# A change to a kernel

A Trainium2 kernel in raw Bass. Each change is traced through the code before it is run; then its result is given, and at the end why.

## The inputs

The reference program's inputs, by name, type and shape:

~~~text
x: float32 [16, 256, 512]
ctx_512: float32 [16, 256, 128]
L0_attn_Wq: float32 [3, 512, 512]
L0_attn_Wk: float32 [3, 512, 512]
L0_attn_Wv: float32 [3, 512, 512]
L0_attn_fc_w: float32 [512, 512]
L0_attn_fc_b: float32 [512]
L0_xattn_Wq: float32 [512, 512]
L0_xattn_Wkv_expand: float32 [1024, 128]
L0_xattn_Wout: float32 [512, 512]
L0_ffn_gate_w: float32 [64, 512]
L0_ffn_w_gate: float32 [64, 512, 352]
L0_ffn_w_up: float32 [64, 512, 352]
L0_ffn_w_down: float32 [64, 352, 512]
L0_ffn_sh_gate: float32 [704, 512]
L0_ffn_sh_up: float32 [704, 512]
L0_ffn_sh_down: float32 [512, 704]
~~~

## The kernel

This version passes the check below. Parts that the changes do not touch are left out, as marked.

~~~python
import math
from contextlib import ExitStack
import concourse.bass as bass
from concourse import mybir
F32 = mybir.dt.float32
F16 = mybir.dt.float16
U32 = mybir.dt.uint32
ALU = mybir.AluOpType
ACT = mybir.ActivationFunctionType
AX = mybir.AxisListType
P = 128
B, N, E = 16, 256, 512
T = B * N
H = 3
NH, HD, L = 16, 32, 128
NX, F, TOPK, CAP = 64, 352, 6, 128
FS = 2 * F
EC = E // P
NB = N // P
FC = 3
F_START = [0, P, F - P]
SC6 = 6
S_START = [0, P, 2 * P, 3 * P, 4 * P, FS - P]
EPS = 1e-5
W_SCALE = 64.0
SLOTS = NX * CAP
DUMMY = T
NO_SLOT = 16384.0
PASSES = [(0, 0), (0, 1), (1, 0)]
class Memory:
    def __init__(self, nc, stack):
        self.nc, self.stack = nc, stack
    def sb(self, name, shape, dt):
        return self.stack.enter_context(self.nc.sbuf_tensor(name, shape, dt))
    def ps(self, name, shape, dt):
        return self.stack.enter_context(self.nc.psum_tensor(name, shape, dt))
    def sem(self, name):
        return self.nc.alloc_semaphore(name)
def own_wait(eng, taken):
    eng.sem_inc(taken, 1)
def inverse_root(dve, link, out, variance, tmp):
    v, bits, t = tmp[:, 0], tmp[:, 1], tmp[:, 2]
    link(dve.tensor_scalar(v, variance, EPS, None, ALU.add))
    link(dve.tensor_scalar(bits.bitcast(U32), v.bitcast(U32), 1, None, ALU.logical_shift_right))
    link(dve.tensor_scalar(out.bitcast(U32), bits.bitcast(U32), -1.0, float(0x5F3759DF), ALU.mult, ALU.add))
    for _ in range(3):
        link(dve.tensor_tensor(t, out, out, ALU.mult))
        link(dve.scalar_tensor_tensor(t, t, -0.5, v, ALU.mult, ALU.mult))
        link(dve.scalar_tensor_tensor(out, t, 1.5, out, ALU.add, ALU.mult))
def build(nc, x, xT, ctxT, wq, wk, wv, fcT, fcb, xwqT, wkvT, woutT, gateT, w_gate, w_up, w_down,
          sgT, suT, sdT, out):
    x2_d = nc.dram_tensor("x2_rows", (T + CAP, E), F32).ap()
    x2T_d = nc.dram_tensor("x2_transposed", (T // P, P, 2 * EC * P), F16).ap()
    table_d = nc.dram_tensor("slot_table", (SLOTS, 2), U32).ap()
    moe_d = nc.dram_tensor("expert_sums", (T + CAP, E), F32).ap()
    with ExitStack() as outer:
# ... lines 57 to 64 left out
        with ExitStack() as s:
            mem = Memory(nc, s)
            w = dict(
                A=mem.sb("A_split", [P, 2, H, EC, E], F16),
                M=mem.sb("M_split", [P, 2, H, EC, E], F16),
# ... lines 70 to 93 left out
def prepare(nc, mem, ident, w, z_cols, wq, wk, wv, fcT, fcb, xwqT, wkvT, woutT, gateT):
    NSTAGE = 4
# ... lines 96 to 105 left out
    def rows(a):
        return a.rearrange("(c p) n -> p c n", p=P)
# ... lines 108 to 117 left out
    def operands_split(kind, h):
        return 2 + 3 * h if kind == "M" else 4 + 3 * h
# ... lines 120 to 127 left out
    def at(n):
        src, dst, cols = items[n]
        st = stage[:, n % NSTAGE, 0:cols]
        return st.rearrange("p (c n) -> p c n", c=src.shape[1]), dst
    with nc.Block() as block:
        @block.sync
        def _(sp):
            for n in range(len(items)):
                if n >= NSTAGE:
                    sp.wait_ge(low, n - NSTAGE + 1)
                sp.dma_start(at(n)[0], items[n][0]).then_inc(staged[n % NSTAGE], 16)
            sp.dma_start(w["bias"][:, :], fcb.rearrange("(a n) -> a n", a=1).broadcast_to([P, E]))\
              .then_inc(bias_in, 16)
            sp.wait_ge(bias_in, 16)
        @block.gpsimd
        def _(pool):
            step = mem.sem("pool_const_step")
            done = [0]
            def then_wait(ins):
                ins.then_inc(step, 1)
                done[0] += 1
                pool.wait_ge(step, done[0])
            then_wait(pool.memset(ident[:, :], 0.0))
            pool.affine_select(out=ident[:, :], in_=ident[:, :], compare_op=ALU.not_equal, fill=1.0,
                               base=0, pattern=[[-1, P]], channel_multiplier=1).then_inc(const, 1)
            pool.memset(w["zeros"][:, :], 0.0).then_inc(const, 1)
            then_wait(pool.memset(w["causal"][:, :], 0.0))
            pool.affine_select(out=w["causal"][:, P:N], in_=w["causal"][:, P:N], compare_op=ALU.is_ge,
                               fill=-1e30, base=0, pattern=[[-1, P]], channel_multiplier=1)\
                .then_inc(const, 1)
            then_wait(pool.memset(w["pick"][:, :, :], 0.0))
            for r in range(4):
                then_wait(pool.affine_select(
                    out=w["pick"][:, :, :], in_=w["pick"][:, :, :], compare_op=ALU.not_equal, fill=-1.0,
                    base=-32 * r, pattern=[[-1, EC], [0, P]], channel_multiplier=1))
            pool.memset(w["ones"][:, :], 1.0).then_inc(const, 1)
            then_wait(pool.memset(w["before"][:, :], 0.0))
            pool.affine_select(out=w["before"][:, :], in_=w["before"][:, :], compare_op=ALU.is_ge,
                               fill=1.0, base=0, pattern=[[-1, P]], channel_multiplier=1).then_inc(const, 1)
            pool.iota(w["iota"][:, :], pattern=[[1, NX]], base=0, channel_multiplier=0,
                      allow_small_or_imprecise_dtypes=True).then_inc(const, 1)
            pool.iota(w["first"][:, :], pattern=[[CAP, NX]], base=0, channel_multiplier=0,
                      allow_small_or_imprecise_dtypes=True).then_inc(const, 1)
            pool.iota(w["token"][:, :], pattern=[[P, NB]], base=0, channel_multiplier=1,
                      allow_small_or_imprecise_dtypes=True).then_inc(const, 1)
            then_wait(pool.iota(empty_id[:, :], pattern=[[0, NX]], base=DUMMY, channel_multiplier=1,
                                allow_small_or_imprecise_dtypes=True))
            then_wait(pool.memset(w["empty"][:, :, :].bitcast(F32), 0.0))
# ... lines 176 to 179 left out
            def split(n):
                act.wait_ge(staged[n % NSTAGE], 16 * (n // NSTAGE + 1))
                src, dst = at(n)
                act.activation(dst(0), src, ACT.Copy, scale=W_SCALE).then_inc(high, 1)
# ... lines 184 to 198 left out
            def split(n):
                dve.wait_ge(high, n + 1)
                src, dst = at(n)
                dve.scalar_tensor_tensor(dst(1), src, W_SCALE, dst(0), ALU.mult, ALU.subtract)\
                   .then_inc(low, 1)
            n = 0
            for j, (kind, h, c) in enumerate(folds):
                while n < min(len(items), operands_split(kind, h) + (c + 1) // 2):
                    split(n)
                    n += 1
                dve.wait_ge(fold_high, j + 1)
                dve.scalar_tensor_tensor(w[kind][:, 1, h, c, :], bank[j % 4][:, :], 1.0 / W_SCALE ** 2,
                                         w[kind][:, 0, h, c, :], ALU.mult, ALU.subtract)\
                   .then_inc(fold_low, 1)
            while n < len(items):
                split(n)
                n += 1
            dve.wait_ge(low, len(items))
            dve.wait_ge(fold_low, len(folds))
        @block.tensor
        def _(pe):
            for j, (kind, h, c) in enumerate(folds):
                pe.wait_ge(low, operands_split(kind, h))
                if j >= 4:
                    pe.wait_ge(fold_low, j - 3)
                left = (vs if kind == "M" else qs)
                right = fs if kind == "M" else ks
                k = 0
                for d in range(EC):
                    for a, b in PASSES:
                        moving = right[:, b, d, :] if kind == "M" else right[:, b, h, d, :]
                        last = pe.matmul(bank[j % 4][:, :], left[:, a, h, d, c * P:(c + 1) * P], moving,
                                         start=(k == 0), stop=(k == 3 * EC - 1))
                        k += 1
                last.then_inc(folded, 1)
BODY = [
    ("Y", 0, 0), ("TX", 0, 0), ("TX", 1, 0), ("Y", 0, 1), ("R", 0, 0), ("V", 0, 0), ("T", 0, 0),
    ("T", 1, 0), ("V", 0, 1), ("Q", 0, 0), ("Q", 1, 0), ("K", 0, 0), ("K", 1, 0), ("CT", 0, 0),
    ("C", 0, 0), ("C", 1, 0), ("RM", 0, 0), ("S", 0, 0), ("S", 0, 1), ("M", 0, 0), ("S1", 0, 0),
    ("Y", 1, 0), ("M", 1, 0), ("Y", 1, 1), ("M", 2, 0), ("V", 1, 0), ("M", 3, 0), ("V", 1, 1),
    ("MT", 0, 0), ("MT", 1, 0), ("S2", 0, 0), ("S", 1, 0), ("S", 1, 1), ("RS", 0, 0), ("ST", 0, 0),
    ("S1", 1, 0), ("Y", 2, 0), ("ST", 1, 0), ("P", 0, 0), ("S2", 1, 0), ("Y", 2, 1), ("ST", 2, 0),
    ("AV", 0, 0), ("P", 1, 0), ("V", 2, 0), ("ST", 3, 0), ("OM", 0, 0), ("AV", 1, 0), ("P", 2, 0),
    ("OM", 1, 0), ("S", 2, 0), ("S", 2, 1), ("S1", 2, 0), ("AV", 2, 0), ("P", 3, 0), ("OM", 2, 0),
    ("AV", 3, 0), ("V", 2, 1), ("OM", 3, 0), ("OUT", 0, 0), ("OUT", 1, 0), ("S2", 2, 0),
    ("LN2", 0, 0), ("O", 0, 0), ("O", 1, 0), ("LN1", 0, 0),
]
A_STEPS = {"Y", "V", "S", "S1", "S2", "O", "LN1"}
X_READER = [s for s in BODY if s[0] in ("Y", "V", "S")][-1]
C_STEPS = {"TX", "R", "RM", "CT", "RS"}
RING_STEPS = {"Y", "V", "S", "O", "T", "Q", "K", "C", "MT", "AV", "OUT", "TX", "R", "CT"}
SPLIT_STEPS = {"Y", "V", "T", "Q", "K", "C", "TX"}
RING = 4
RING_A, RING_B, RING_C = 20, 16, 4
LINKS_A, LINKS_B, LINKS_C = 20, 18, 12
def done_before(i, per_a, per_b=0, per_c=0):
    if isinstance(i, int):
        return per_a * min(i, B) + per_b * min(max(i - 1, 0), B) + per_c * min(max(i - 2, 0), B)
    return i * (per_a + per_b + per_c) - (per_b + 2 * per_c)
def attend(nc, mem, ident, w, spare, x, xT, ctxT, x2_d, x2T_d, table_d, moe_d):
    x_in = mem.sb("x_in", [P, NB, E], F32)
    xT_in = mem.sb("xT_in", [P, EC, N], F32)
    c_in = mem.sb("ctx_in", [P, N], F32)
    xb = mem.sb("x_plus_bias", [P, NB, E], F32)
    xs = mem.sb("xT_split", [P, 2, EC, N], F16)
    cs = mem.sb("ctx_split", [P, 2, N], F16)
    e32 = mem.sb("exp_scores", [P, NB, N], F32)
    ws = mem.sb("weights_split", [P, 2, H, NB, N], F16)
    srow = mem.sb("score_rows", [P, NB, 4], F32)
    pre = mem.sb("pre_norm", [P, NB, E], F32)
    stats = mem.sb("stats", [P, NB, 6], F32)
    mv = mem.sb("mean_var", [P, NB, 2], F32)
    rstd = mem.sb("rstd", [P, NB], F32)
    root_tmp = mem.sb("root_tmp", [P, 3, NB], F32)
    x1 = mem.sb("x1", [P, NB, E], F32)
    x1s = mem.sb("x1T_split", [P, 2, EC, N], F16)
    q = mem.sb("q_split", [P, 2, EC, N], F16)
    k = mem.sb("k_split", [P, 2, EC, N], F16)
    cv = mem.sb("cv_split", [P, 2, NB, E], F16)
    mx = mem.sb("maxima", [P, NB, P], F32)
    mT = mem.sb("maxima_T", [P, N], F16)
    at_col = [0]
    def spare_cols(n):
        at_col[0] += n
        return spare[:, at_col[0] - n:at_col[0]]
    p32 = spare_cols(2 * 4 * (N + P)).rearrange("p (s r n) -> p s r n", s=2, r=4)
    ps = spare_cols(2 * 4 * (N + P)).bitcast(F16).rearrange("p (s a r n) -> p s a r n", s=2, a=2, r=4)
    v = spare_cols(H * NB * E).bitcast(F16).rearrange("p (a h t n) -> p a h t n", a=2, h=H, t=NB)
# ... lines 287 to 313 left out
    full = mem.sem("ring_full")
    high = mem.sem("ring_high_half")
    free = mem.sem("ring_free")
# ... lines 317 to 322 left out
    quad_max = mem.sem("quad_max")
    pexp = mem.sem("quad_exp")
    pmask = mem.sem("causal_masked")
    phigh = mem.sem("p_high_half")
    pready = mem.sem("p_ready")
    ohigh = mem.sem("cross_out_high")
    oready = mem.sem("cross_out_ready")
    x2_stored, x2T_stored = mem.sem("x2_stored"), mem.sem("x2T_stored")
    filled, slots_empty = mem.sem("dram_filled"), mem.sem("slots_empty")
    rmax, rexp = mem.sem("router_max"), mem.sem("router_exp")
# ... lines 333 to 336 left out
    dve_step = mem.sem("dve_step")
    xfer = mem.sem("pool_high_half")
    taken = mem.sem("waits_taken")
    FULL = lambda steps: {s: n for n, s in enumerate(x for x in steps if x[0] in RING_STEPS)}
    SPLIT = lambda steps: {s: n for n, s in enumerate(x for x in steps if x[0] in SPLIT_STEPS)}
    class Body:
        def __init__(self, i):
            self.i = i
            self.a = not (isinstance(i, int) and i >= B)
            self.b = not (isinstance(i, int) and not 1 <= i <= B)
            self.c = not (isinstance(i, int) and i < 2)
            self.steps = [s for s in BODY if
                          (self.a if s[0] in A_STEPS else self.c if s[0] in C_STEPS else self.b)]
            self.ring, self.split = FULL(self.steps), SPLIT(self.steps)
        def is_(self, i):
            return isinstance(self.i, int) and self.i == i
        def job(self, *step):
            return done_before(self.i, RING_A, RING_B, RING_C) + (self.ring[step] + 1)
        def last_job(self, *step):
            steps = [s for s in BODY if s in FULL(BODY) and (s[0] in A_STEPS or not self.is_(1))]
            after = len(steps) - 1 - steps.index(step)
            return done_before(self.i, RING_A, RING_B, RING_C) - after
        def high(self, *step):
            return done_before(self.i, 12, 8, 2) + (self.split[step] + 1)
        def n(self, per_a, per_b, per_c, extra):
            return done_before(self.i, per_a, per_b, per_c) + extra
        def bank(self, *step):
            return bank[self.ring[step] % RING]
        def reuse(self, eng, *step):
            j = self.ring[step]
            if not (self.is_(0) and j < RING):
                eng.wait_ge(free, done_before(self.i, RING_A, RING_B, RING_C) + (j - RING + 1))
    def bodies(eng, emit):
        emit(Body(0))
        emit(Body(1))
        with eng.Fori(2, B) as i:
            emit(Body(i))
        emit(Body(B))
        emit(Body(B + 1))
    x_d = x.rearrange("(t p) e -> p t e", p=P)
    xT_d = xT.rearrange("(c p) t -> p c t", p=P)
    with nc.Block() as block:
        @block.sync
        def _(sp):
            def fills():
                sp.dma_start(table_d.rearrange("(e p) c -> p e c", p=CAP), w["empty"][:, :, :])\
                  .then_inc(slots_empty, 16)
                n = 0
                for r in range(0, T, 2 * P):
                    sp.dma_start(moe_d[r:r + 2 * P, :].rearrange("(p r) n -> p (r n)", r=2), w["zeros"][:, :])\
                      .then_inc(filled, 16)
                    n += 1
                for d in (moe_d, x2_d):
                    sp.dma_start(d[T:T + CAP, :], w["zeros"][:, 0:E]).then_inc(filled, 16)
                    n += 1
                return n
            filling = [0]
            def emit(b):
                i = b.i
                if b.a:
                    if not b.is_(0):
                        sp.wait_ge(xT_split, b.n(1, 0, 0, 0))
                    sp.dma_start(xT_in[:, :, :], xT_d[:, :, bass.ds(i * N, N)]).then_inc(xT_loaded, 16)
                if b.b:
                    if not b.is_(1):
                        sp.wait_ge(ctx_split_, b.n(0, 1, 0, 0))
                    sp.dma_start(c_in[:, :], ctxT[:, bass.ds((i - 1) * N, N)]).then_inc(ctx_loaded, 16)
                if b.a:
                    if not b.is_(0):
                        sp.wait_ge(xb_ready, b.n(1, 0, 0, 0))
                    sp.dma_start(x_in[:, :, :], x_d[:, bass.ds(i * NB, NB), :]).then_inc(x_loaded, 16)
                if b.c:
                    sp.wait_ge(ln2, b.n(0, 0, 1, 1))
                    sp.dma_start(x2_d[bass.ds((i - 2) * N, N), :].rearrange("(t p) e -> p t e", p=P),
                                 x2[:, :, :]).then_inc(x2_stored, 16)
                    sp.wait_ge(free, b.job("TX", 1, 0))
                    sp.dma_start(x2T_d[bass.ds((i - 2) * NB, NB), :, :].rearrange("t p n -> p t n"),
                                 x2s[:, :, :, :, :].rearrange("p t a c n -> p t (a c n)"))\
                      .then_inc(x2T_stored, 16)
                if b.is_(0):
                    filling[0] = fills()
            sp.sem_inc(x2T_stored, 1)
            bodies(sp, emit)
            sp.wait_ge(x2_stored, 16 * B)
            sp.wait_ge(x2T_stored, 16 * B + 1)
            sp.wait_ge(filled, 16 * filling[0])
        @block.gpsimd
        def _(pool):
            def emit(b):
                if b.a:
                    pool.wait_ge(xT_loaded, b.n(16, 0, 0, 16))
                    if not b.is_(0):
                        pool.wait_ge(full, b.last_job(*X_READER))
                    own_wait(pool, taken)
                    pool.tensor_copy(xs[:, 0, :, :], xT_in[:, :, :]).then_inc(xfer, 1)
                    pool.wait_ge(xfer, b.n(1, 1, 0, 1))
                    pool.tensor_tensor(xs[:, 1, :, :], xT_in[:, :, :], xs[:, 0, :, :], ALU.subtract)\
                        .then_inc(xT_split, 1)
                if b.b:
                    pool.wait_ge(ctx_loaded, b.n(0, 16, 0, 16))
                    if not b.is_(1):
                        pool.wait_ge(full, b.last_job("C", 1, 0))
                    own_wait(pool, taken)
                    pool.tensor_copy(cs[:, 0, :], c_in[:, :]).then_inc(xfer, 1)
                    pool.wait_ge(xfer, b.n(1, 1, 0, 2 if b.a else 1))
                    pool.tensor_tensor(cs[:, 1, :], c_in[:, :], cs[:, 0, :], ALU.subtract)\
                        .then_inc(ctx_split_, 1)
                if b.a:
                    pool.wait_ge(x_loaded, b.n(16, 0, 0, 16))
                    if not b.is_(0):
                        pool.wait_ge(ln1, b.n(1, 0, 0, 0))
                    for t in range(NB):
                        last = pool.tensor_tensor(xb[:, t, :], x_in[:, t, :], w["bias"][:, :], ALU.add)
                    last.then_inc(xb_ready, 1)
                if b.c:
                    pool.wait_ge(rec_ready, b.n(0, 0, 1, 1))
                    own_wait(pool, taken)
                    for tb in range(NB):
                        for c in range(TOPK):
                            pool.indirect_dma_start(
                                table_d, bass.IndirectOffsetOnAxis(ap=sloti[:, tb, c:c + 1], axis=0),
                                rec[:, tb, c, :], None, bounds_check=SLOTS - 1, oob_is_err=False)\
                                .then_inc(scattered, 16)
                if b.b:
                    for g in range(EC):
                        pool.wait_ge(pexp, b.n(0, 4, 0, g + 1))
                        own_wait(pool, taken)
                        pool.affine_select(
                            out=p32[:, g % 2, :, 0:2 * P], in_=p32[:, g % 2, :, 0:2 * P],
                            compare_op=ALU.is_ge, fill=0.0, base=0, pattern=[[0, 4], [0, 2], [1, P]],
                            channel_multiplier=-1).then_inc(pmask, 1)
                if b.is_(0):
                    pool.wait_ge(slots_empty, 16)
                    pool.sem_inc(rec_used, 1)
                if b.c:
                    pool.wait_ge(scattered, 16 * NB * TOPK * b.n(0, 0, 1, 1))
                    pool.sem_inc(rec_used, 1)
            bodies(pool, emit)
            pool.wait_ge(scattered, 16 * NB * TOPK * B)
        @block.tensor
        def _(pe):
            def product(out_, left, right, chunks, inc=None):
                n = 0
                for c in range(chunks):
                    for a, b in PASSES:
                        last = pe.matmul(out_, left(a, c), right(b, c), start=(n == 0),
                                         stop=(n == 3 * chunks - 1))
                        n += 1
                return last
            def emit(b):
                for s in b.steps:
                    name, g, h = s
                    if s in b.ring:
                        b.reuse(pe, *s)
                        o = b.bank(*s)
                    if name == "Y":
                        if h == 0 and g == 0:
                            pe.wait_ge(xT_split, b.n(1, 0, 0, 1))
                        for l in range(2):
                            f = 2 * h + l
                            last = product(o[:, l * N:(l + 1) * N],
                                           lambda a, c: w["A"][:, a, g, c, f * P:(f + 1) * P],
                                           lambda a, c: xs[:, a, c, :], EC)
                    elif name == "V":
# ... lines 501 to 506 left out
                    elif name == "O":
                        pe.wait_ge(free, b.job("V", H - 1, 1))
                        pe.wait_ge(wready, b.n(H, 0, 0, H))
                        last = product(o[:, :],
                                       lambda a, c: ws[:, a, c // NB, c % NB, g * P:(g + 1) * P],
                                       lambda a, c: v[:, a, c // NB, c % NB, :], H * NB)
                    elif name in ("T", "TX"):
                        src = x1 if name == "T" else x2
                        pe.wait_ge(ln1 if name == "T" else ln2, b.n(0, 1, 0, 1) if name == "T" else b.n(0, 0, 1, 1))
# ... lines 516 to 538 left out
                    elif name == "M":
                        if g == 0:
                            pe.wait_ge(free, b.job("K", 1, 0))
                            if not b.is_(1):
                                pe.wait_ge(pexp, b.n(0, 4, 0, 0))
                        else:
                            pe.wait_ge(quad_max, b.n(0, 4, 0, g))
# ... lines 546 to 550 left out
                        last.then_inc(quad_full, 1)
                    elif name == "MT":
                        pe.wait_ge(quad_max, b.n(0, 4, 0, 4))
                        last = pe.transpose(o[:, 0:P], mx[:, g, :], ident[:, :])
                    elif name == "ST":
                        if g == 0:
                            pe.wait_ge(free, b.job("MT", 1, 0))
                        else:
                            pe.wait_ge(pexp, b.n(0, 4, 0, g))
                        for lo, hi, k0, q0 in ((0, P, P, P), (P, P + N, 0, 0)):
                            for n, (a, c) in enumerate(PASSES):
# ... lines 562 to 569 left out
                        last.then_inc(quad_full, 1)
                    elif name == "AV":
                        pe.wait_ge(pready, b.n(0, 4, 0, g + 1))
                        if g == 0:
# ... lines 574 to 585 left out
                        for kb, q0, lo in ((0, 0, P), (1, P, 0)):
                            for c in range(2):
# ... lines 588 to 593 left out
                                n += 1
                    elif name == "OUT":
                        pe.wait_ge(oready, b.n(0, 4, 0, 4))
                        last = product(o[:, :], lambda a, c: os_[:, a, c, g * P:(g + 1) * P],
                                       lambda a, c: w["wout"][:, a, c, :], EC)
                    elif name == "R":
                        pe.wait_ge(free, b.job("TX", 1, 0))
                        for t in range(NB):
                            last = product(o[:, t * NX:(t + 1) * NX],
                                           lambda a, c: x2s[:, t, a, c, :],
                                           lambda a, c: w["gate"][:, a, c, :], EC)
                    elif name == "CT":
                        pe.wait_ge(chosen_ready, b.n(0, 0, 1, 1))
                        pe.matmul(o[:, 0:NX], w["before"][:, :], chosen[:, 0, :], start=True, stop=False)
# ... lines 608 to 630 left out
        SC = 1.0 / math.sqrt(E)
        @block.scalar
        def _(act):
            def emit(b):
                for s in b.steps:
                    name, g, h = s
                    if s in b.split:
                        act.wait_ge(full, b.job(*s))
                        if name == "TX" and g == 0:
                            act.wait_ge(x2T_stored, b.n(0, 0, 16, 1))
                        src, half, scale = halves(name, g, h, b.bank(*s))
                        act.activation(half(0), src, ACT.Copy, scale=scale).then_inc(high, 1)
                    elif name == "S":
                        act.wait_ge(smax, b.n(2 * H, 0, 0, 2 * g + h + 1))
                        if not (b.is_(0) and g == 0):
                            act.wait_ge(wready, b.n(H, 0, 0, g))
                        act.activation(e32[:, h, :], b.bank(*s)[:, 0:N], ACT.Exp, scale=SC,
                                       bias=srow[:, h, 1:2], accum_out=srow[:, h, 2:3]).then_inc(sexp, 1)
                    elif name == "S1":
                        for t in range(NB):
                            act.wait_ge(free, b.job("S", g, t))
                            act.activation(ws[:, 0, g, t, :], e32[:, t, :], ACT.Copy,
                                           scale=srow[:, t, 3:4]).then_inc(whigh, 1)
                    elif name == "ST":
                        act.wait_ge(quad_full, b.n(0, 8, 0, 4 + g + 1))
                        if not (b.is_(1) and g < 2):
                            act.wait_ge(pready, b.n(0, 4, 0, g - 1))
                        act.activation(p32[:, g % 2, :, :], quad[:, :, 0:N + P], ACT.Exp).then_inc(pexp, 1)
                    elif name == "P":
                        act.wait_ge(pmask, b.n(0, 4, 0, g + 1))
                        if g >= 2:
                            act.wait_ge(full, b.job("AV", g - 2, 0))
                        act.activation(ps[:, g % 2, 0, :, :], p32[:, g % 2, :, :], ACT.Copy).then_inc(phigh, 1)
                    elif name == "OM":
                        act.wait_ge(free, b.job("AV", g, 0))
                        act.activation(os_[:, 0, g, :], o32[:, g % 2, :], ACT.Copy).then_inc(ohigh, 1)
                    elif name == "RM":
                        act.wait_ge(rmax, b.n(0, 0, 1, 1))
                        for t in range(NB):
# ... lines 670 to 675 left out
        def _(dve):
# ... lines 677 to 680 left out
            def emit(b):
                links[0] = 0
                def link(ins):
                    ins.then_inc(dve_step, 1)
                    links[0] += 1
                    dve.wait_ge(dve_step, done_before(b.i, LINKS_A, LINKS_B, LINKS_C) + (1 + links[0]))
                def norm(pre, dst, done):
                    for t in range(NB):
                        last = dve.bn_stats(stats[:, t, :], pre[:, t, :])
                    link(last)
                    own_wait(dve, taken)
                    for t in range(NB):
                        last = dve.bn_aggr(mv[:, t, :], stats[:, t, :])
                    link(last)
                    inverse_root(dve, link, rstd[:, :], mv[:, :, 1], root_tmp)
                    for t in range(NB):
                        last = dve.tensor_scalar(dst[:, t, :], pre[:, t, :], mv[:, t, 0:1], rstd[:, t:t + 1],
                                                 ALU.subtract, ALU.mult)
                    last.then_inc(done, 1)
                for s in b.steps:
                    name, g, h = s
                    o = b.bank(*s) if s in b.ring else None
                    if s in b.split:
                        dve.wait_ge(high, b.high(*s))
                        src, half, scale = halves(name, g, h, o)
                        if name == "TX":
                            for t in range(NB):
                                last = dve.scalar_tensor_tensor(half(1)[:, t], src[:, t], scale,
# ... lines 709 to 713 left out
                    elif name == "S":
                        dve.wait_ge(full, b.job(*s))
                        link(dve.reduce_max(srow[:, h, 0:1], o[:, 0:N], axis=AX.X))
                        dve.tensor_scalar(srow[:, h, 1:2], srow[:, h, 0:1], -SC, None, ALU.mult)\
                           .then_inc(smax, 1)
                    elif name == "S1":
                        for t in range(NB):
                            dve.wait_ge(sexp, b.n(2 * H, 0, 0, 2 * g + t + 1))
                            dve.reciprocal(srow[:, t, 3:4], srow[:, t, 2:3]).then_inc(free, 1)
                    elif name == "S2":
                        dve.wait_ge(whigh, b.n(2 * H, 0, 0, 2 * g + 2))
                        for t in range(NB):
# ... lines 726 to 728 left out
                    elif name == "O":
# ... lines 730 to 732 left out
                        dve.scalar_tensor_tensor(pre[:, g, :], o[:, :], 1.0 / H, xb[:, g, :],
                                                 ALU.mult, ALU.add).then_inc(free, 1)
                    elif name == "LN1":
                        dve.wait_ge(free, b.job("O", 1, 0))
                        norm(pre, x1, ln1)
                    elif name == "M":
                        dve.wait_ge(quad_full, b.n(0, 8, 0, g + 1))
                        own_wait(dve, taken)
                        for qb, lo, n in ((0, 0, P), (1, P, N)):
                            for r in range(4):
                                last = dve.tensor_tensor_reduce(
                                    out=quad[:, r, lo:lo + n], in0=quad[:, r, lo:lo + n],
                                    in1=w["causal"][:, N - n:N], scale=1.0, scalar=-3e38,
                                    op0=ALU.add, op1=ALU.max, accum_out=mx[:, qb, 32 * r + g:32 * r + g + 1])
                        last.then_inc(quad_max, 1)
                    elif name == "MT":
                        dve.wait_ge(full, b.job(*s))
                        dve.tensor_copy(mT[:, g * P:(g + 1) * P], o[:, 0:P]).then_inc(free, 1)
                    elif name == "P":
                        dve.wait_ge(phigh, b.n(0, 4, 0, g + 1))
                        dve.tensor_tensor(ps[:, g % 2, 1, :, :], p32[:, g % 2, :, :], ps[:, g % 2, 0, :, :],
                                          ALU.subtract).then_inc(pready, 1)
                    elif name == "AV":
                        dve.wait_ge(full, b.job(*s))
                        link(dve.reciprocal(rden[:, :], o[:, N:2 * N]))
                        dve.tensor_tensor(o32[:, g % 2, :], o[:, 0:N], rden[:, :], ALU.mult)\
                           .then_inc(free, 1)
                    elif name == "OM":
                        dve.wait_ge(ohigh, b.n(0, 4, 0, g + 1))
                        dve.tensor_tensor(os_[:, 1, g, :], o32[:, g % 2, :], os_[:, 0, g, :], ALU.subtract)\
                           .then_inc(oready, 1)
                    elif name == "OUT":
                        dve.wait_ge(full, b.job(*s))
                        dve.scalar_tensor_tensor(pre2[:, g, :], o[:, :], 1.0 / W_SCALE, x1[:, g, :],
                                                 ALU.mult, ALU.add).then_inc(free, 1)
                    elif name == "LN2":
                        dve.wait_ge(free, b.job("OUT", 1, 0))
                        if not b.is_(1):
                            dve.wait_ge(x2_stored, b.n(0, 16, 0, 0))
                        norm(pre2, x2, ln2)
                    elif name == "R":
                        dve.wait_ge(full, b.job(*s))
                        dve.tensor_copy(lg[:, :, :], o[:, 0:NB * NX].rearrange("p (t n) -> p t n", t=NB))\
                           .then_inc(free, 1)
                        dve.wait_ge(free, b.job(*s))
                        own_wait(dve, taken)
                        for t in range(NB):
                            last = dve.max(top[:, t, :], lg[:, t, :])
                        link(last)
                        dve.tensor_scalar(rrow[:, :, 0:1], top[:, :, 0:1], -1.0 / W_SCALE, None, ALU.mult)\
                           .then_inc(rmax, 1)
                        for t in range(NB):
                            last = dve.max_index(topi[:, t, :], top[:, t, :], lg[:, t, :])
                        link(last)
                        link(dve.tensor_copy(topf[:, :, :], topi[:, :, :]))
                        for t in range(NB):
                            last = dve.tensor_tensor(
                                hot[:, t, :, :], w["iota"][:, :].unsqueeze(1).to_broadcast([P, TOPK, NX]),
                                topf[:, t, 0:TOPK].unsqueeze(2).to_broadcast([P, TOPK, NX]), ALU.is_equal)
                        link(last)
                        for t in range(NB):
                            with nc.allow_low_precision(reason="the sum is 0 or 1"):
                                last = dve.tensor_reduce(
                                    chosen[:, t, :], hot[:, t, :, :].rearrange("p k e -> p e k"),
                                    axis=AX.X, op=ALU.add)
                        last.then_inc(chosen_ready, 1)
                    elif name == "RM":
                        dve.wait_ge(rec_used, b.n(0, 0, 1, 1))
                        dve.wait_ge(rexp, b.n(0, 0, 2 * NB, 2 * NB))
                        link(dve.reciprocal(rrow[:, :, 2:3], rrow[:, :, 1:2]))
                        for t in range(NB):
                            dve.tensor_scalar(rec[:, t, :, 1].bitcast(F32), etop[:, t, 0:TOPK], rrow[:, t, 2:3],
# ... lines 805 to 807 left out
                        link(dve.tensor_scalar(w["token"][:, :], w["token"][:, :], float(N), None, ALU.add))
                    elif name == "CT":
                        dve.wait_ge(full, b.job(*s))
                        count = o[:, 0:NB * NX].rearrange("p (t n) -> p t n", t=NB)
                        dve.tensor_scalar(over[:, :, :], count, float(CAP), NO_SLOT, ALU.is_ge, ALU.mult)
                        dve.tensor_tensor(slot[:, :, :], count,
                                          w["first"][:, :].unsqueeze(1).to_broadcast([P, NB, NX]),
                                          ALU.add).then_inc(free, 1)
                        link(dve.tensor_tensor(total[:, :], total[:, :], chosen[:, 0, :], ALU.add))
                        link(dve.tensor_tensor(total[:, :], total[:, :], chosen[:, 1, :], ALU.add))
                    elif name == "RS":
                        dve.wait_ge(free, b.job("CT", 0, 0))
                        link(dve.tensor_tensor(slot[:, :, :], slot[:, :, :], over[:, :, :], ALU.add))
                        for t in range(NB):
# ... lines 822 to 826 left out
                        dve.tensor_copy(sloti[:, :, :], slotk[:, :, :]).then_inc(rec_ready, 1)
                assert links[0] == LINKS_A * b.a + LINKS_B * b.b + LINKS_C * b.c, (links[0], b.a, b.b, b.c)
            bodies(dve, emit)
MOE = [
# ... lines 831 to 834 left out
MOE_JOBS = {s: n for n, s in enumerate(x for x in MOE if not x[0].startswith("W"))}
MOE_BANK = [n % 8 for n in range(16)] + [3]
MOE_SPLITS = [s for s in MOE if s[0] in ("X", "HT", "SHT")]
MOE_GATES = [s for s in MOE if s[0] in ("G", "SG")]
MOE_UPS = [s for s in MOE if s[0] in ("U", "SU")]
MOE_WEIGHTS = [s for s in MOE if s[0].startswith("W")]
def experts(nc, mem, ident, z, w_gate, w_up, w_down, x2_d, x2T_d, table_d, moe_d, shared_stage,
            sgT, suT, sdT):
    BODIES = T // P
    NJ = len(MOE_JOBS)
    HALF = FS // 2
    assert NX == 2 * BODIES and HALF <= 512 and len(MOE_BANK) == NJ
    shared = dict(SG=mem.sb("shared_gate", [P, 2, EC, FS], F16), SU=mem.sb("shared_up", [P, 2, EC, FS], F16),
                  SD=mem.sb("shared_down", [P, 2, SC6, E], F16))
    wf = dict(WG=mem.sb("gate_in", [P, 2, EC * F], F32), WU=mem.sb("up_in", [P, 2, EC * F], F32),
              WD=mem.sb("down_in", [P, 2, FC * E], F32))
    wh = dict(WG=mem.sb("w_gate_split", [P, 2, 2, EC * F], F16), WU=mem.sb("w_up_split", [P, 2, 2, EC * F], F16),
              WD=mem.sb("w_down_split", [P, 2, 2, FC * E], F16))
# ... lines 853 to 877 left out
    full, high, free = mem.sem("moe_full"), mem.sem("moe_high"), mem.sem("moe_free")
    silu = mem.sem("silu_ready")
    prod = mem.sem("hidden_ready")
    added = mem.sem("expert_added")
    taken = mem.sem("waits_taken_3")
    def count(order, i, step):
        return i * len(order) + (order.index(step) + 1)
    def job(i, *step):
        return i * NJ + (MOE_JOBS[step] + 1)
    def bank_of(step):
        return banks[MOE_BANK[MOE_JOBS[step]]]
    def reuse(eng, i, step, first):
        j = MOE_JOBS[step]
        earlier = [n for n in range(j) if MOE_BANK[n] == MOE_BANK[j]]
        if earlier:
            eng.wait_ge(free, i * NJ + (earlier[-1] + 1))
        elif not first:
            before = max(n for n in range(NJ) if MOE_BANK[n] == MOE_BANK[j])
            eng.wait_ge(free, i * NJ + (before + 1 - NJ))
    def bodies(eng, emit):
        emit(0, True)
        with eng.Fori(1, BODIES) as i:
            emit(i, False)
    with nc.Block() as block:
        @block.sync
        def _(sp):
            sp.dma_start(records[:, :, :], table_d.rearrange("(e p) c -> p e c", p=CAP)).then_inc(records_in, 16)
            def emit(i, first):
# ... lines 906 to 909 left out
                for s in range(2):
# ... lines 911 to 917 left out
                    for k, a in (("WG", w_gate), ("WU", w_up)):
                        if not first:
                            sp.wait_ge(w_low, count(MOE_WEIGHTS, i - 1, (k, s)))
                        sp.dma_start(wf[k][:, s, :],
                                     a[bass.ds(e, 1), :, :].rearrange("o (p c) f -> p (o c f)", c=EC))\
                          .then_inc(w_in[k, s], 16)
                    if s == 0:
                        if not first:
                            sp.wait_ge(full, job(i - 1, "SU", 1))
                        sp.dma_start(x2t[:, :, :, :].rearrange("p a c n -> p (a c n)"),
# ... lines 928 to 936 left out
                    sp.dma_start(down[FC * P - F:P, FC - 1, :],
                                 w_down[bass.ds(e, 1), (FC - 1) * P:F, :].rearrange("o p n -> p (o n)"))\
                      .then_inc(w_in["WD", s], 16)
                if not first:
                    sp.wait_ge(free, job(i - 1, "SD", 0))
                sp.dma_start(x2n[:, :], x2_d[bass.ds(i * P, P), :]).then_inc(x2n_in, 16)
            bodies(sp, emit)
        @block.gpsimd
        def _(pool):
            def gather(i, first):
                for s in range(2):
                    if not first:
                        pool.wait_ge(gathered[s], 16 * i)
                        pool.wait_ge(full, job(i - 1, "X", s))
                        own_wait(pool, taken)
                    pool.tensor_copy(gi[:, s, :], records[:, bass.ds(2 * i + s, 1), 0]).then_inc(index_ready, 1)
                    pool.wait_ge(index_ready, (4 * i - 2 if not first else 0) + (s + 1))
                    own_wait(pool, taken)
                    pool.indirect_dma_start(xg[:, s, :], None, x2_d,
                                            bass.IndirectOffsetOnAxis(ap=gi[:, s, :], axis=0),
                                            bounds_check=T + CAP - 1).then_inc(gathered[s], 16)
            def add(i, first, gathers_after):
                for s in range(2):
                    pool.wait_ge(free, job(i, "D", s))
                    if not (first and s == 0):
                        pool.wait_ge(added, 32 * i + 16 * s)
                    own_wait(pool, taken)
                    pool.tensor_copy(si[:, s, :], records[:, bass.ds(2 * i + s, 1), 0]).then_inc(index_ready, 1)
                    pool.wait_ge(index_ready, 4 * i + (2 + gathers_after + s + 1))
                    own_wait(pool, taken)
                    pool.indirect_dma_start(moe_d, bass.IndirectOffsetOnAxis(ap=si[:, s, :], axis=0),
                                            d32[:, s, :], None, bounds_check=T + CAP - 1,
                                            compute_op=ALU.add).then_inc(added, 16)
# ... lines 970 to 979 left out
        def _(pe):
            def product(out_, left, right, chunks):
                n = 0
                for c in range(chunks):
                    for a, b in PASSES:
                        last = pe.matmul(out_, left(a, c), right(b, c), start=(n == 0),
                                         stop=(n == 3 * chunks - 1))
                        n += 1
                return last
            def emit(i, first):
                for step in MOE:
                    name, s = step
                    if step not in MOE_JOBS:
                        continue
                    reuse(pe, i, step, first)
# ... lines 995 to 1037 left out
        def halves(step):
            name, s = step
            if name == "X":
                return EC * P, lambda a: xgs[:, s, a, :, :].rearrange("p c n -> p (c n)")
            if name == "HT":
                return FC * P, lambda a: hs[:, s, a, :, :].rearrange("p f n -> p (f n)")
            return FC * P, lambda a: shs[:, a, FC * s:FC * (s + 1), :].rearrange("p f n -> p (f n)")
        def silu_of(name, s):
            return silu32[:, s, :] if name in ("G", "U") else ssilu32[:, s * HALF:(s + 1) * HALF]
        @block.scalar
        def _(act):
            def split_shared(name):
                act.activation(shared[name][:, 0, :, :].rearrange("p c n -> p (c n)"),
                               shared_stage[name], ACT.Copy, scale=W_SCALE).then_inc(shared_high, 1)
            act.wait_ge(sg_in, 16)
            split_shared("SG")
            def emit(i, first):
                for step in MOE:
# ... lines 1056 to 1067 left out
                    elif name in wf:
                        act.wait_ge(w_in[name, s], (16 * i + 16) * (2 if name == "WD" else 1))
                        if not first:
                            act.wait_ge(full, job(i - 1, name[1], s))
                        act.activation(wh[name][:, s, 0, :], wf[name][:, s, :], ACT.Copy, scale=W_SCALE)\
                           .then_inc(w_high, 1)
                    elif step in MOE_GATES:
                        act.wait_ge(full, job(i, *step))
                        if not first:
                            act.wait_ge(prod, count(MOE_UPS, i - 1, ("U" if name == "G" else "SU", s)))
                        act.activation(silu_of(name, s), bank_of(step)[:, 0:F if name == "G" else HALF],
# ... lines 1079 to 1086 left out
            def split_shared(n, name):
                dve.wait_ge(shared_high, n + 1)
                dve.scalar_tensor_tensor(shared[name][:, 1, :, :].rearrange("p c n -> p (c n)"),
                                         shared_stage[name], W_SCALE,
                                         shared[name][:, 0, :, :].rearrange("p c n -> p (c n)"),
                                         ALU.mult, ALU.subtract).then_inc(shared_low, 1)
# ... lines 1093 to 1135 left out
def finish(nc, mem, moe_d, z, out):
    R = 4
    TILES = T // (P * R)
# ... lines 1139 to 1149 left out
    def rows(d, n):
        return d[n * P * R:(n + 1) * P * R, :].rearrange("(r p) n -> p r n", r=R)
    with nc.Block() as block:
        @block.sync
        def _(sp):
            for n in range(TILES):
                if n >= 2:
                    sp.wait_ge(summed, n - 1)
                sp.dma_start(a[:, n % 2], rows(moe_d, n)).then_inc(loaded[n % 2], 16)
# ... lines 1159 to 1161 left out
            def link(ins):
                ins.then_inc(step, 1)
                links[0] += 1
                dve.wait_ge(step, links[0])
# ... lines 1166 to 1197 left out
def kernel(x, ctx_512, L0_attn_Wq, L0_attn_Wk, L0_attn_Wv, L0_attn_fc_w, L0_attn_fc_b, L0_xattn_Wq,
# ... lines 1199 to 1203 left out
    def rows(a):
        return np.ascontiguousarray(a)
# ... lines 1206 to 1217 left out
    args = [nc.dram_tensor(f"in_{k}", a.shape, mybir.dt.from_np(a.dtype), kind="ExternalInput").ap()
            for k, a in arrays.items()]
    out = nc.dram_tensor("out_rows_dram", (T, E), F32, kind="ExternalOutput").ap()
# ... lines 1221 to 1224 left out
~~~

## The check

Each version is built for the chip and then run in the instruction-level simulator with its race detector on. The run must end, and the outputs must be finite and agree with the reference within bounds. A version can fail by a data race, a semaphore race, a deadlock, NaN or inf, wrong values, a read of memory that it has not written, or a refusal by the build. The simulator fills memory that was never written with NaN and refuses most reads of bytes that still belong to an earlier tile.

## Change 1, to the kernel above

~~~diff
--- before.py
+++ after.py
@@ -232,16 +232,16 @@
                         k += 1
                 last.then_inc(folded, 1)
 BODY = [
-    ("Y", 0, 0), ("TX", 0, 0), ("TX", 1, 0), ("Y", 0, 1), ("R", 0, 0), ("V", 0, 0), ("T", 0, 0),
-    ("T", 1, 0), ("V", 0, 1), ("Q", 0, 0), ("Q", 1, 0), ("K", 0, 0), ("K", 1, 0), ("CT", 0, 0),
-    ("C", 0, 0), ("C", 1, 0), ("RM", 0, 0), ("S", 0, 0), ("S", 0, 1), ("M", 0, 0), ("S1", 0, 0),
-    ("Y", 1, 0), ("M", 1, 0), ("Y", 1, 1), ("M", 2, 0), ("V", 1, 0), ("M", 3, 0), ("V", 1, 1),
-    ("MT", 0, 0), ("MT", 1, 0), ("S2", 0, 0), ("S", 1, 0), ("S", 1, 1), ("RS", 0, 0), ("ST", 0, 0),
-    ("S1", 1, 0), ("Y", 2, 0), ("ST", 1, 0), ("P", 0, 0), ("S2", 1, 0), ("Y", 2, 1), ("ST", 2, 0),
-    ("AV", 0, 0), ("P", 1, 0), ("V", 2, 0), ("ST", 3, 0), ("OM", 0, 0), ("AV", 1, 0), ("P", 2, 0),
-    ("OM", 1, 0), ("S", 2, 0), ("S", 2, 1), ("S1", 2, 0), ("AV", 2, 0), ("P", 3, 0), ("OM", 2, 0),
-    ("AV", 3, 0), ("V", 2, 1), ("OM", 3, 0), ("OUT", 0, 0), ("OUT", 1, 0), ("S2", 2, 0),
-    ("LN2", 0, 0), ("O", 0, 0), ("O", 1, 0), ("LN1", 0, 0),
+    ("Y", 0, 0), ("Y", 0, 1), ("V", 0, 0), ("V", 0, 1), ("T", 0, 0), ("T", 1, 0), ("TX", 0, 0),
+    ("TX", 1, 0), ("K", 0, 0), ("K", 1, 0), ("R", 0, 0), ("Q", 0, 0), ("Q", 1, 0), ("C", 0, 0),
+    ("C", 1, 0), ("CT", 0, 0), ("S", 0, 0), ("S", 0, 1), ("M", 0, 0), ("S1", 0, 0), ("Y", 1, 0),
+    ("M", 1, 0), ("Y", 1, 1), ("M", 2, 0), ("V", 1, 0), ("M", 3, 0), ("S2", 0, 0), ("S", 1, 0),
+    ("S", 1, 1), ("S1", 1, 0), ("V", 1, 1), ("MT", 0, 0), ("MT", 1, 0), ("S2", 1, 0), ("RM", 0, 0),
+    ("Y", 2, 0), ("ST", 0, 0), ("RS", 0, 0), ("Y", 2, 1), ("ST", 1, 0), ("P", 0, 0), ("S", 2, 0),
+    ("S", 2, 1), ("S1", 2, 0), ("AV", 0, 0), ("P", 1, 0), ("ST", 2, 0), ("OM", 0, 0), ("AV", 1, 0),
+    ("ST", 3, 0), ("P", 2, 0), ("OM", 1, 0), ("V", 2, 0), ("P", 3, 0), ("V", 2, 1), ("S2", 2, 0),
+    ("AV", 2, 0), ("OM", 2, 0), ("AV", 3, 0), ("O", 0, 0), ("OM", 3, 0), ("O", 1, 0), ("LN1", 0, 0),
+    ("OUT", 0, 0), ("OUT", 1, 0), ("LN2", 0, 0),
 ]
 A_STEPS = {"Y", "V", "S", "S1", "S2", "O", "LN1"}
 X_READER = [s for s in BODY if s[0] in ("Y", "V", "S")][-1]
@@ -448,6 +448,14 @@
                     for t in range(NB):
                         last = pool.tensor_tensor(xb[:, t, :], x_in[:, t, :], w["bias"][:, :], ALU.add)
                     last.then_inc(xb_ready, 1)
+                if b.b:
+                    for g in range(EC):
+                        pool.wait_ge(pexp, b.n(0, 4, 0, g + 1))
+                        own_wait(pool, taken)
+                        pool.affine_select(
+                            out=p32[:, g % 2, :, 0:2 * P], in_=p32[:, g % 2, :, 0:2 * P],
+                            compare_op=ALU.is_ge, fill=0.0, base=0, pattern=[[0, 4], [0, 2], [1, P]],
+                            channel_multiplier=-1).then_inc(pmask, 1)
                 if b.c:
                     pool.wait_ge(rec_ready, b.n(0, 0, 1, 1))
                     own_wait(pool, taken)
@@ -457,14 +465,6 @@
                                 table_d, bass.IndirectOffsetOnAxis(ap=sloti[:, tb, c:c + 1], axis=0),
                                 rec[:, tb, c, :], None, bounds_check=SLOTS - 1, oob_is_err=False)\
                                 .then_inc(scattered, 16)
-                if b.b:
-                    for g in range(EC):
-                        pool.wait_ge(pexp, b.n(0, 4, 0, g + 1))
-                        own_wait(pool, taken)
-                        pool.affine_select(
-                            out=p32[:, g % 2, :, 0:2 * P], in_=p32[:, g % 2, :, 0:2 * P],
-                            compare_op=ALU.is_ge, fill=0.0, base=0, pattern=[[0, 4], [0, 2], [1, P]],
-                            channel_multiplier=-1).then_inc(pmask, 1)
                 if b.is_(0):
                     pool.wait_ge(slots_empty, 16)
                     pool.sem_inc(rec_used, 1)
~~~

### Trace

1. The diff, hunk by hunk.
   - Hunk 1 replaces the order of `BODY`. Everything derived from it moves: `X_READER`, `ring`, `split`, the bank `ring[step] % 4`, all `job`, `high`, `last_job` and `reuse` values, and the order on PE, ACT and DVE.
   - Hunks 2 and 3 move the Pool block of four `affine_select` on `p32` (waits `pexp`, increments `pmask`) from after the scatter block (waits `rec_ready`, increments `scattered`) to before it.

2. Counts. Ring steps in the new list, in order: Y00 0, Y01 1, V00 2, V01 3, T0 4, T1 5, TX0 6, TX1 7, K0 8, K1 9, R 10, Q0 11, Q1 12, C0 13, C1 14, CT 15, S00 16, S01 17, Y10 18, Y11 19, V10 20, S10 21, S11 22, V11 23, MT0 24, MT1 25, Y20 26, Y21 27, S20 28, S21 29, AV0 30, AV1 31, V20 32, V21 33, AV2 34, AV3 35, O0 36, O1 37, OUT0 38, OUT1 39. That is 40 = 20+16+4. The old list held 66 steps. The new one has nine rows of seven plus three, also 66. S1 and S2 appear three times each; M, ST, P and OM four times; RM, RS, LN1 and LN2 once. Nothing is lost. The link assertion counts steps only, so it holds.

3. Banks between bodies. Body 0 has 20 ring jobs, body 1 has 36, a full body 40, body B 20 and body B+1 only TX0, TX1, R, CT. All are multiples of 4, so `ring % 4` stays continuous. In `reuse`, `done_before(i)+j-3` frees the job four earlier.

4. `free` must be raised once per ring job in job order. Most increments are DVE at the ring step. S is different: its increment is in "S1", one per t. S00 and S01 (16, 17) are freed at S1,0. Is a later ring step freed before it? Between S01 and S1,0 only M0 stands. S10, S11 are followed at once by S1,1. S20, S21 are followed at once by S1,2. The order holds. R and CT increment in their own steps, AV and MT likewise.

5. Does any PE step before S1 need something freed after it? Y10 (18) needs `free` 15, CT's predecessor; Y11 needs 16. V11 (23) follows S1,1 and needs 20. AV0 (30) needs job 27, Y20. These are behind it in DVE order.

6. Attention order: who reads `x1` and when is LN1 placed? LN1 now runs before OUT0, OUT1 and LN2. `OUT` on DVE computes `pre2 = o/W_SCALE + x1[:, g, :]`, the residual of image i-1. LN1 executes `norm(pre, x1, ln1)`, which writes `x1` for image i. In the new order "O" 0, "O" 1, LN1, then OUT 0, OUT 1. Question: does OUT now add the wrong image's x1? `x1 = mem.sb("x1", [P, NB, E], F32)` has one buffer, with no index on parity. The old order had OUT before LN1. In body 2, LN1 writes x1 of image 2 and OUT of image 1 then adds x1 of image 2.

7. Checking whether a copy saves the residual: `pre2[:, g, :]`, o, `x1[:, g, :]` are the only operands printed, and `norm(pre, dst, done)` writes `dst[:, t, :]` where `dst` is `x1`. DVE runs LN1 and OUT in `b.steps` order. In body 1, b.a and b.b are both true: T0, T1 read x1 of image 0, LN1 overwrites it with image 1, and OUT adds image 1's rows to image 0's cross attention. This repeats through body B-1 = 15. Only body B (a false, no LN1) adds the right rows. So x2 is wrong for 15 of 16 images, by a whole normalised residual, of order one. The result is finite: layer norm of it, router, experts.

8. Does the reordering also race? LN1's write of `x1` against PE reading it for "T": the T transposes are done once `free` passes T1, which DVE increments or waits on earlier. OUT reads x1 after LN1's final `tensor_scalar` on the same engine. LN1's last instruction only increments `ln1`; is it ordered before OUT's read? OUT waits `full` for job OUT0. PE reaches OUT0 after O1; `oready` 4 comes from OM3, before O1. PE's OUT0 reuse waits for `free` of job 35, AV3, and that does not follow LN1. So nothing in the printed lines orders LN1's writes of `x1` before DVE's OUT read: no wait on `ln1` stands between them. The Trainium skill says that the DRAIN does not make a same-engine read-after-write safe, and that a semaphore is needed. In LN1, `norm` writes `dst[:, 0]`, then `dst[:, 1]` with `last.then_inc(done, 1)`, with no link wait. Then `dve.wait_ge(full, b.job("OUT",0,0))` and a read of `x1[:, 0, :]`. Between dependent DVE instructions the detector demands a wait or an explicit drain, as the `link` after every dependent instruction and the `dve.wait_ge(free, b.job("O", 1, 0))` before LN1's read of `pre` show. That makes an unordered write and read of `x1`.

9. Could another wait cover it? `full` of OUT0 is incremented by PE; PE's waits leading to it are `oready`, `free` 35 and earlier ones, none of which is reached only after LN1. PE waits `ln1` only at "T" of the next body. OUT1 needs `free` 36, also before LN1. Then LN2 waits `free` of OUT1 and links, too late. The gap is present in body 1, the first with both LN1 and OUT.

10. Pool order. Pool now waits `pexp` 1 to 4 before the scatter. ST3's exp needs `pready` 2 (P1), which needs `pmask` 2 on Pool. RS only needs CT and RM. RM waits `rec_used` b.n(0,0,1,1), raised by Pool at the end of the previous body; that waits `scattered` of the previous body. No cycle: RM of body i needs Pool's body i-1 end, which needs `rec_ready` of i-1 and `pexp` of i-1, both earlier.

11. Other hazards. X_READER becomes V21 (33), still the last reader of xs; `last_job` for body 1 drops C steps and counts 36 jobs. `last_job("C",1,0)` is consistent. O waits `free` of V21. The "M" wait `free` of K1 is satisfied earlier. T waits `ln1` n(0,1,0,1), raised in the previous body. TX's `ln2` likewise; R waits TX1. Those close on printed lines; lines 516-538 are left out. "LN2" writes x2 at the end of the body and TX reads next body; ordering unchanged.

12. Weighing. Two consequences come from the one move of LN1 before OUT: the `x1` read is of the wrong image, and that same read is not ordered after LN1's writes. The race is met in body 1, whatever the values, and the detector stops there before outputs are compared. The forecast is a data race on `x1`, with wrong values as the alternative if the detector treats the DVE pair as ordered.

Verdict before the run: it fails with a data race (chance of passing: 3 in 100).

### Result

The version failed with a data race.

~~~text
RaceCondition: Single-core race (core 0)
READ(x1) without proper synchronization with prior op WRITE(x1) which is DVE instruction #241, but this READ is only synchronized with DVE instructions through #240.
Prior Instruction I-4402 : DVE TensorScalarPtr wait:S[dve_step]>=45 out=[dt.float32@x1_set:[[1024, 128], [1, 512]]] in=[dt.float32@pre_norm_set:[[1024, 128], [1, 512]], dt.float32@mean_var_set:[[4, 128], [1, 1]], dt.float32@rstd_set:[[2, 128], [1, 1]]] op0=AluOpType.subtract reverse0=False op1=AluOpType.mult reverse1=False apply_transpose=False is_tensor_scalar_addr=False is_scalar_tensor_tensor=False is_tensor_tensor_scan=False negate_second_output=False 
Current Instruction I-4405 : DVE TensorScalarPtr wait:S[ring_full]>=55 out=[dt.float32@x2_plus_shared_set+13824:[[16384, 128], [1, 512]]] in=[dt.float32@ring2_set:[[512, 128], [1, 512]], 0.015625, dt.float32@x1_set:[[1024, 128], [1, 512]]] op0=AluOpType.mult reverse0=False op1=AluOpType.add reverse1=False apply_transpose=False is_tensor_scalar_addr=False is_scalar_tensor_tensor=True is_tensor_tensor_scan=False negate_second_output=False  update:S[ring_free]++1
~~~

## Trying a fix

Steps 8 and 9 found it: write #241 is LN1's last `tensor_scalar` into `x1`; OUT's read waits only `ring_full` >= 55, and the message has it synchronized only through #240. LN1 must follow OUT, which also cures step 6. Likewise M's `K` wait no longer covers Q1, now after K1.

~~~diff
--- before.py
+++ after.py
@@ -241,6 +241,6 @@
     ("S", 2, 1), ("S1", 2, 0), ("AV", 0, 0), ("P", 1, 0), ("ST", 2, 0), ("OM", 0, 0), ("AV", 1, 0),
     ("ST", 3, 0), ("P", 2, 0), ("OM", 1, 0), ("V", 2, 0), ("P", 3, 0), ("V", 2, 1), ("S2", 2, 0),
-    ("AV", 2, 0), ("OM", 2, 0), ("AV", 3, 0), ("O", 0, 0), ("OM", 3, 0), ("O", 1, 0), ("LN1", 0, 0),
-    ("OUT", 0, 0), ("OUT", 1, 0), ("LN2", 0, 0),
+    ("AV", 2, 0), ("OM", 2, 0), ("AV", 3, 0), ("O", 0, 0), ("OM", 3, 0), ("O", 1, 0), ("OUT", 0, 0),
+    ("OUT", 1, 0), ("LN1", 0, 0), ("LN2", 0, 0),
 ]
 A_STEPS = {"Y", "V", "S", "S1", "S2", "O", "LN1"}
@@ -539,5 +539,5 @@
                     elif name == "M":
                         if g == 0:
-                            pe.wait_ge(free, b.job("K", 1, 0))
+                            pe.wait_ge(free, b.job("Q", 1, 0))
                             if not b.is_(1):
                                 pe.wait_ge(pexp, b.n(0, 4, 0, 0))
~~~

OUT now reads the previous image's `x1`, and the links of LN1 stand between that read and the new write. Ring order and link totals stay the same. The Q1 wait also covers K1, whose job is earlier, and DVE frees Q1 before it reaches M, so no cycle arises. The remaining risk is a left-out wait for q, k or `cv` that relied on the old order of Q, K and C. Chance of passing: 82 in 100.

The patched version passed the check.

The run confirms that OUT before LN1 ends the race; the patched version was not run on a chip. The patch cures the fault and gives up LN1's place ahead of OUT. "LN1's last `tensor_scalar`": the message shows the t = 0 write, the first of two. The Q1 hunk was not tested alone and is not proven: it rests on left-out lines 546-550, and S01's `reuse` already covers Q1 wherever S steps run.

## Why change 1 failed

The deciding rule is the message's, for two DVE operations: a read needs a wait that reaches the write. The Trainium skill agrees that program order and the DRAIN do not make a DVE read-after-write safe. Before the change, OUT took its residual ahead of LN1 in each body.

A chip would be harmed. Even with perfect ordering, images 0 to 14 would get the next image's residual. The stale read itself is less certain there: the t = 1 write stands between, and the skill reports that one intervening DVE op removed staleness.

The trace in hindsight. The trace's forecast was right: step 6 found the order and steps 8 and 9 the missing wait.

Step 1, "Everything derived from it moves: X_READER": `X_READER` is ("V", 2, 1) in both lists. Step 8, "`free` of job 35, AV3": count 35 is ring index 34, AV2. Step 10, "raised by Pool at the end of the previous body": in body 2 the value 1 comes from body 0, after `slots_empty`. Step 11, "drops C steps and counts 36 jobs": for body 1 the filter keeps only A steps, 20 jobs. Step 11, "`last_job("C",1,0)` is consistent": in body 2 it gives 56 - 25 = 31, while C 1 of body 1 is job 32, since CT now follows it in the list; Pool's earlier `pexp` waits cover the gap, and the patched version, which keeps that count, passed.

Step 11 also passed over Q1, which now comes after the K1 that M waits for. In body 16, which has no S steps, CT's `reuse` reaches only Q0, and M 1 to M 3 follow Q1 through `quad_max`. Whether M 0 needs Q1 depends on left-out lines 546-550.

The wrong values of step 7 were never reached by a run, since the race ended the first one; the patched version lacks that fault. Step 11 left lines 516-538 open.

To carry over. When a step list of a software-pipelined kernel is reordered, check for each single-buffered tensor that the last reader of the previous image still precedes the writer of the next, and that a wait orders any new write-then-read, also where both run on the DVE.
